# A change to a kernel

A Trainium2 kernel in raw Bass. Each change is traced through the code before it is run; then its result is given, and at the end why.

## The inputs

From the reference program:

~~~python
kernel_name = 'mk_xattn_seq_d4_seqx_r8_5d1ffe'
~~~

The reference program's inputs, by name, type and shape:

~~~text
x: float32 [64, 64, 256]
ctx_2048: float32 [64, 64, 256]
mask_BxS2_bf1: bool [64, 64]
L0_xattn_Wn: float32 [64, 64]
L0_xattn_bn: float32 [64]
L0_xattn_Wm: float32 [64, 64]
L0_xattn_bm: float32 [64]
L0_xattn_Wl: float32 [64, 64]
L0_xattn_bl: float32 [64]
L0_xattn_Wo: float32 [64, 64]
L0_xattn_bo: float32 [64]
L1_xattn_Wq: float32 [256, 256]
L1_xattn_Wk: float32 [256, 256]
L1_xattn_Wv: float32 [256, 256]
L1_xattn_Wo: float32 [256, 256]
L1_xattn_ln_gamma: float32 [256]
L1_xattn_ln_beta: float32 [256]
L1_xattn_gate: float32 [1]
L2_xattn_Wq: float32 [256, 256]
L2_xattn_Wk: float32 [256, 256]
L2_xattn_Wv: float32 [256, 256]
L2_xattn_Wo: float32 [256, 256]
L2_xattn_ln_gamma: float32 [256]
L2_xattn_ln_beta: float32 [256]
L2_xattn_gate: float32 [1]
L3_xattn_w_q: float32 [256, 256]
L3_xattn_w_k: float32 [256, 256]
L3_xattn_w_v: float32 [256, 256]
L3_xattn_w_o: float32 [256, 256]
L3_xattn_alpha: float32 []
~~~

## The kernel

This version passes the check below. Parts that the changes do not touch are left out, as marked.

~~~python
from contextlib import ExitStack
import concourse.bass as bass
from concourse import mybir
F32 = mybir.dt.float32
F32R = mybir.dt.float32r
U8 = mybir.dt.uint8
ALU = mybir.AluOpType
ACT = mybir.ActivationFunctionType
AX_X = mybir.AxisListType.X
P = 128
B, C, D = 64, 64, 256
NH, HD = 16, 16
GB = 8
NG = B // GB
NP = GB // 2
TOK = GB * C
HALF = TOK // 2
NK = D // P
NJ = NH // 2
EPS = 1e-5
VW = HD * 2 + 1
V0W = C + 1
def group_order(front):
    def p(name, i):
        return [("P", name, i)]
    def at(kind, l, *i):
        return [(kind, l, n) for n in i]
    def S(l, i):
        return at("S", l, i)
    def X(l, i):
        return at("X", l, i)
    def T(l, i):
        return at("T", l, i)
    def A(l, i):
        return at("A", l, i)
    def nxt(step):
        return [step] if front else []
    f = front_order() if front else [[]] * 12
    f = [[s] if s else [] for s in f]
    o = [("SC", 0)]
    o += S(0, 0) + S(0, 1) + X(0, 0) + p("K1", 0) + T(0, 0)
    for b in range(2, GB):
        o += S(0, b) + X(0, b - 1) + A(0, b - 2) + T(0, b - 1)
        o += {3: p("K1", 1), 6: p("Q1", 0), 7: X(0, 7) + p("V1", 0)}.get(b, [])
        o += nxt(("ST", b // 2 - 1)) if b % 2 else []
    o += S(1, 0) + A(0, 6) + T(0, 7) + S(1, 1) + X(1, 0) + p("V1", 1) + A(0, 7) + nxt(("ST", 3)) + nxt(("MV", 0))
    o += S(1, 2) + X(1, 1) + p("K2", 0) + S(1, 3) + p("Q1", 1) + T(1, 0) + X(1, 2) + p("K2", 1)
    o += A(1, 0) + S(1, 4) + X(1, 3) + S(1, 5) + T(1, 1) + X(1, 4)
    o += S(1, 6) + A(1, 1) + X(1, 5) + S(1, 7) + T(1, 2) + X(1, 6) + p("V2", 0) + p("AT1", 0)
    o += A(1, 2) + X(1, 7) + p("O1", 0) + T(1, 3) + p("V2", 1) + p("Q2", 0)
    o += A(1, 3) + S(2, 0) + S(2, 1) + X(2, 0) + p("AT1", 1) + p("K3", 0)
    o += S(2, 2) + X(2, 1) + p("O1", 1) + S(2, 3) + T(2, 0) + X(2, 2) + p("K3", 1) + p("Q2", 1)
    o += A(2, 0) + S(2, 4) + X(2, 3) + S(2, 5) + T(2, 1) + X(2, 4)
    o += S(2, 6) + A(2, 1) + X(2, 5) + S(2, 7) + T(2, 2) + X(2, 6) + p("V3", 0) + p("AT2", 0)
    o += A(2, 2) + X(2, 7) + p("O2", 0) + T(2, 3) + p("V3", 1)
    o += A(2, 3) + S(3, 0) + p("AT2", 1) + f[0] + f[1] + p("O2", 1) + X(3, 0) + f[2] + f[3]
    o += S(3, 1) + T(3, 0) + p("XN", 0) + X(3, 1) + f[4] + f[5] + p("XN", 1) + T(3, 1) + p("PV", 0) + f[6] + f[7]
    return o + p("PV", 1) + f[8] + f[9] + f[10] + f[11]
def front_order():
    return [("P", n, i) for n in ("xT", "cT", "nT", "Mn", "Mm", "V0") for i in range(2)]
def prologue_order():
    def p(*names):
        return [("P", n, 0) for n in names]
    f = front_order()
    o = p("W0T") + f[0:2] + [("ST", n) for n in range(NP)] + [("MV", 0)] + p("MS") + f[2:4] + [("NM", 0), ("TG", 0)]
    o += p("Wq1", "Wk1", "Wv1") + f[4:8] + p("Wq2", "Wk2", "Wv2") + [("KB", 1)] + p("Wo3T", "M3", "Wo1", "VW3", "W0")
    o += [("KB", 2)] + p("VB1", "Wo2", "VB2")
    return o + f[8:]
def build(nc, x, ctx_in, mask, w, cst, out):
    ORDER = group_order(True)
    LAST_ORDER = group_order(False)
    PROLOGUE = prologue_order()
    FRONT = front_order()
    SPLIT_WEIGHTS = [s for s in PROLOGUE if s[0] == "P" and s not in FRONT and (s[1][0] == "W" and s[1][1] in "qkv" or s[1] in ("Wo1", "Wo2", "M3", "VW3"))]
    def numbered(order, kind):
        n, at = 0, {}
        for s in order:
            if kind == "A" and s[0] == "A" and s[1] == 0:
                at[s] = n
                n += s[2] % 2
            elif s[0] == kind:
                per = {"T": {1: 2, 2: 2}, "A": {1: 2, 2: 2}}.get(kind, {}).get(s[1], 1)
                at[s] = n
                n += per
        return at, n
    p_at, p_n = numbered(ORDER, "P")
    p_at_last, _ = numbered(LAST_ORDER, "P")
    p_at_pro, p_n_pro = numbered(PROLOGUE, "P")
    s_at, s_n = numbered(ORDER, "S")
    t_at, t_n = numbered(ORDER, "T")
    a_at, a_n = numbered(ORDER, "A")
    assert p_n % 2 == 0 and s_n % 2 == 0 and t_n % 2 == 0 and a_n % 2 == 0
    PRO_FILLS = [(p_n_pro + 7 - i) // 8 for i in range(8)]
    P_BASE = PRO_FILLS[0]
    assert P_BASE == PRO_FILLS[1] > 1
    def p_count(g, step, last):
        if g is None:
            n = p_at_pro[step]
            return n % 8, n // 8 + 1
        n = (p_at_last if last else p_at)[step]
        return n % 2, g * (p_n // 2) + (P_BASE + n // 2 + 1)
    def ring_count(g, n, total):
        fills = g * (total // 2) + (n // 2 + 1)
        return n % 2, fills, g * (total // 2) + (n // 2 + 2)
    with ExitStack() as stack:
        def sb(name, shape, dt=F32):
            return stack.enter_context(nc.sbuf_tensor(name, shape, dt))
        def pair_of(name, shape):
            return sb(name + "_hi", shape, F32R), sb(name + "_lo", shape, F32R)
        def sem(name):
            return stack.enter_context(nc.semaphore(name))
        def bank(name):
            return stack.enter_context(nc.psum_tensor(name, [P, 512], F32))
        const = sb("const", [P, 2 * P + 6])
        ident = const[:, 0:P]
        block = const[:, P:2 * P]
# ... lines 117 to 135 left out
        mask_sum = sb("mask_sum", [P, B // 2])
        mix_col = sb("mix_col", [P, B // 2])
        half_neg = sb("half_neg", [P, 2 * NP])
        x_raw = sb("x_raw", [P, NP, D])
        c_raw = sb("c_raw", [P, NP, D])
        mrow_u8 = sb("mrow_u8", [P, NP, P], U8)
        drop_row = sb("drop_row", [P, NP, P])
        stats = sb("stats", [P, 2 * NP, 6])
        mean_var = sb("mean_var", [P, 2 * NP, 2])
        var_eps = sb("var_eps", [P, 2 * NP])
        rstd = sb("rstd", [P, 2 * NP])
        x_norm = sb("x_norm", [P, NP, D])
        c_norm = sb("c_norm", [P, NP, D])
        mix = sb("mix", [P, NP, P])
        xT = sb("xT", [P, NK, TOK])
        cT = pair_of("cT", [P, NK, TOK])
        nT = pair_of("nT", [P, NK, TOK])
        mn = sb("mn", [P, NP, D])
        mm = sb("mm", [P, NP, D])
        v0 = sb("v0", [P, GB, 2, V0W])
# ... lines 156 to 167 left out
        shifted = sb("shifted", [P, 2, 512])
        wo3T = shifted[:, :, 0:D]
        probs = work[:, 0:4, :]
        probsT = work[:, 4:8, :]
        recip = sb("recip", [P, 2, 8])
        x_scaled = sb("x_scaled", [P, 2, 2, C])
        attn = xT[:].rearrange("t k n -> t (k n)").rearrange("t (p h j d) -> t p h j d", p=NP, h=2, j=NJ)
        attnT = pair_of("attnT", [P, 2, HALF])
        k3T = sb("k3T", [P, NK, TOK])
        v3 = sb("v3", [P, NP, D])
        sums3 = sb("sums3", [P, 2, 2])
        recip3 = sb("recip3", [P, 2, 2])
        probs3 = sb("probs3", [P, NP, 2, C])
# ... lines 181 to 186 left out
        weighted = [bank("weighted0"), bank("weighted1")]
        proj = [bank("proj0"), bank("proj1")] + scores + turned + weighted
        proj_full, proj_free = [sem(f"proj_full{i}") for i in range(8)], [sem(f"proj_free{i}") for i in range(8)]
        scores_full, scores_free = [sem(f"scores_full{i}") for i in range(2)], [sem(f"scores_free{i}") for i in range(2)]
        turned_full, turned_free = [sem(f"turned_full{i}") for i in range(2)], [sem(f"turned_free{i}") for i in range(2)]
        weighted_full, weighted_free = [sem(f"weighted_full{i}") for i in range(2)], [sem(f"weighted_free{i}") for i in range(2)]
# ... lines 193 to 204 left out
        mix_step, mix_ready = sem("mix_step"), sem("mix_ready")
# ... lines 206 to 216 left out
        def w_in(m):
            return m.rearrange("(k p) h -> p k h", p=P)
        @blk.sync
        def _(sp):
            def hold(signal, n):
                sp.wait_ge(signal, n)
                sp.sem_inc(sp_held, 1)
            def load_group(g):
                sp.dma_start(mrow_u8[:].rearrange("r p k -> r (p k)"),
                             m_g[g].unsqueeze(0).broadcast_to([P, TOK])).then_inc(group_loaded, 16)
                sp.dma_start(x_raw[:], x_g[g]).then_inc(group_loaded, 16)
                sp.dma_start(c_raw[:], c_g[g]).then_inc(group_loaded, 16)
            def iteration(g, last):
                if not last:
                    for i in range(2):
                        hold(proj_full[i], g * (p_n // 2) + P_BASE)
                    hold(normed, g + 1)
                    hold(mix_ready, g + 1)
                    load_group(g + 1)
                for q in range(2):
                    i, n = p_count(g, ("P", "PV", q), last)
                    hold(proj_free[i], n)
                    sp.dma_start(y_g[g, q], result[:, 2 * q:2 * q + 2, :]).then_inc(stored, 16)
                sp.wait_ge(stored, 32 * g + 32)
                sp.sem_inc(result_free, 1)
            sp.dma_start(const[:], cst).then_inc(const_loaded, 16)
            sp.dma_start(mask_u8[:], mask.rearrange("(p h) s -> p (h s)", h=2)).then_inc(mask_loaded, 16)
            load_group(0)
            for n in "qkvo":
                sp.dma_start(raw[n + "1"][:], w_in(w[f"L1_xattn_W{n}"])).then_inc(w1_loaded, 16)
            for l in (1, 2):
                for k in range(NK):
                    sp.dma_start(gamma[:, l - 1, k:k + 1], w[f"L{l}_xattn_ln_gamma"][P * k:P * k + P].unsqueeze(1)).then_inc(scales_loaded, 16)
                sp.dma_start(beta_row[:, l - 1, :], w[f"L{l}_xattn_ln_beta"].unsqueeze(0).broadcast_to([P, D])).then_inc(scales_loaded, 16)
                sp.dma_start(gates[:, l - 1:l], w[f"L{l}_xattn_gate"].unsqueeze(0).broadcast_to([P, 1])).then_inc(scales_loaded, 16)
            sp.dma_start(gates[:, 2:3], w["L3_xattn_alpha"].unsqueeze(0).broadcast_to([P, 1])).then_inc(scales_loaded, 16)
            for n in "qkvo":
                sp.dma_start(raw[n + "2"][:], w_in(w[f"L2_xattn_W{n}"])).then_inc(w2_loaded, 16)
            for i, n in enumerate(("bn", "bm", "bl")):
                sp.dma_start(w0_cols[:, i:i + 1], w[f"L0_xattn_{n}"].unsqueeze(1).unsqueeze(0).broadcast_to([2, C, 1])).then_inc(b0_loaded, 16)
            sp.dma_start(bo_row, w["L0_xattn_bo"].unsqueeze(0).broadcast_to([P, C])).then_inc(b0_loaded, 16)
            sp.sem_inc(result_free, 1)
            for i in range(8):
                sp.wait_ge(proj_full[i], PRO_FILLS[i])
            with sp.Fori(0, NG - 1) as g:
                iteration(g, False)
            iteration(NG - 1, True)
        @blk.tensor
        def _(pe):
            def split_product(o, lhs, rhs, first, last):
                (lh, ll), (rh, rl) = lhs, rhs
                pe.matmul(o, lh, rh, start=first, stop=False)
                pe.matmul(o, lh, rl, start=False, stop=False)
                return pe.matmul(o, ll, rh, start=False, stop=last)
            def cut(hl, *index):
                return hl[0][index], hl[1][index]
            ALL = slice(None)
            def features_by_tokens(o, wname, m, operand):
                for k in range(NK):
                    mm_ = split_product(o, cut(wT[wname], ALL, k, slice(P * m, P * m + P)), cut(operand, ALL, k, ALL),
                                        k == 0, k == NK - 1)
                return mm_
            def half_group(o, wname, operand):
                for m in range(NK):
                    mm_ = features_by_tokens(o[:, HALF * m:HALF * m + HALF], wname, m, operand)
                return mm_
            def tokens_by_features(o, operand, wname, p):
                for k in range(NK):
                    mm_ = split_product(o, cut(operand, ALL, k, slice(P * p, P * p + P)), cut(wT[wname], ALL, k, ALL),
                                        k == 0, k == NK - 1)
                return mm_
            def wait_copied(g, last, steps, filling=None):
                base = 0 if g is None else g * (p_n // 2)
                need = {}
                for step in steps:
                    bk, n = p_count(None if g is None else 0, step, last)
                    need[bk] = max(need.get(bk, 0), n)
                if filling:
                    bk, n = p_count(None if g is None else 0, filling, last)
                    need[bk] = max(need.get(bk, 0), n - 1)
                for bk, n in need.items():
                    if n:
                        pe.wait_ge(proj_free[bk], base + n)
            def proj_step(g, step, last):
                _, name, i = step
                bk, n = p_count(g, step, last)
                o = proj[bk]
                used = [("P", "AT" + name[1], i)] if name in ("O1", "O2") else []
                if g is None and name in ("Mn", "Mm", "V0"):
                    used = [("P", "W0" if name == "V0" else "W0T", 0)]
                wait_copied(g, last, used, filling=step)
                if name == "xT":
                    if i == 0 and g is None:
                        pe.wait_ge(group_loaded, 48)
                    elif i == 0:
                        pe.wait_ge(group_loaded, g * 48 + 96)
                    for p in range(NP):
# ... lines 314 to 317 left out
                elif name == "nT":
                    if i == 0:
                        pe.wait_ge(normed, 1 if g is None else g + 2)
                        pe.wait_ge(mix_ready, 1 if g is None else g + 2)
                    for p in range(NP):
                        mm_ = pe.matmul(o[:, P * p:P * p + P], c_norm[:, p, P * i:P * i + P], mix[:, p, :],
# ... lines 324 to 329 left out
                    for q in range(2):
                        for s in range(2):
                            mm_ = pe.matmul(o[:, (2 * q + s) * P:(2 * q + s + 1) * P], c_raw[:, 2 * i + q, P * s:P * s + P],
                                            wv0[:], start=True, stop=True)
                elif name in ("K1", "K2", "K3"):
                    l = int(name[1])
                    mm_ = features_by_tokens(o[:], f"k{l}", i, nT if l < 3 else cT)
                elif name in ("V1", "V2", "V3"):
                    l = int(name[1])
                    for q in range(2):
                        mm_ = tokens_by_features(o[:, D * q:D * q + D], nT if l < 3 else cT, f"v{l}", 2 * i + q)
                elif name in ("Q1", "Q2"):
                    l = int(name[1])
                    pe.wait_ge(state_split, 4 * g + (2 * l - 1 + i))
                    mm_ = half_group(o, f"q{l}", state_hl)
                elif name in ("AT1", "AT2"):
                    for q in range(2):
                        p = 2 * i + q
                        for c in range(2):
                            ba, _, na = ring_count(g, a_at[("A", int(name[2]), p)] + c, a_n)
                            pe.wait_ge(weighted_free[ba], na)
                        for h in range(2):
                            mm_ = pe.transpose(o[:, (2 * q + h) * P:(2 * q + h + 1) * P],
# ... lines 353 to 360 left out
                elif name == "PV":
                    bt, _, nt = ring_count(g, t_at[("T", 3, i)], t_n)
                    pe.wait_ge(turned_free[bt], nt)
                    for q in range(2):
                        p = 2 * i + q
                        mm_ = pe.matmul(o[:, D * q:D * q + D], probsT[:, i, P * q:P * q + P], v3[:, p, :], start=True, stop=True)
                mm_.then_inc(proj_full[bk], 1)
            def weight_step(step):
                name = step[1]
                bk, n = p_count(None, step, False)
                o = proj[bk]
                wait_copied(None, False, {"W0": [("P", "W0T", 0)], "MS": [("P", "W0T", 0)], "VW3": [("P", "Wo3T", 0)]}.get(name, []), filling=step)
                if name == "W0T":
                    pe.wait_ge(const_loaded, 16)
                    pe.wait_ge(w0_ready, 2)
                    pe.wait_ge(mask_ready, 1)
                    for i in range(3):
                        pe.transpose(o[:, P * i:P * i + P], w0_bd[:, i, :], ident)
                    mm_ = pe.transpose(o[:, 3 * P:3 * P + B // 2], mask_f[:], ident[0:B // 2, 0:B // 2])
                elif name == "W0":
                    pe.wait_ge(bl_ready, 1)
                    pe.matmul(o[:, 0:P], bl_wide, w0T[:, 2, :], start=True, stop=True)
                    mm_ = pe.matmul(o[:, P:2 * P], w0_bd[:, 3, :], w0T[:, 2, :], start=True, stop=True)
                elif name == "MS":
                    mm_ = pe.matmul(o[:, 0:B // 2], block, mask_col[:], start=True, stop=True)
                elif name == "Wo3T":
                    pe.wait_ge(w3_loaded, 64)
                    for k in range(NK):
                        for m in range(NK):
                            mm_ = pe.transpose(o[:, D * k + P * m:D * k + P * m + P], raw["o3"][:, m, P * k:P * k + P], ident)
                elif name == "M3":
                    for k in range(NK):
                        for m in range(NK):
                            mm_ = pe.matmul(o[:, D * k:D * k + D], raw["k3"][:, m, P * k:P * k + P], raw["q3"][:, m, :],
                                            start=m == 0, stop=m == NK - 1)
                elif name == "VW3":
                    for k in range(NK):
                        for m in range(NK):
                            mm_ = pe.matmul(o[:, D * k:D * k + D], raw["v3"][:, m, P * k:P * k + P], wo3T[:, m, :],
                                            start=m == 0, stop=m == NK - 1)
                elif name in ("VB1", "VB2"):
                    l = int(name[2])
                    pe.wait_ge(bias_step, 2 * l)
                    for m in range(NK):
                        mm_ = pe.transpose(o[:, P * m:P * m + P], v_bias_wide[:, l - 1, m, :], ident)
                else:
                    which, l = name[1], name[2]
                    if which == "q":
                        pe.wait_ge(w1_loaded if l == "1" else w2_loaded, 64)
                    src = raw[which + l] if which != "o" else o_sorted[int(l) - 1]
                    if which == "o":
                        pe.wait_ge(o_sorted_ready, int(l))
                    for k in range(NK):
                        for m in range(NK):
                            mm_ = pe.transpose(o[:, D * k + P * m:D * k + P * m + P], src[:, m, P * k:P * k + P], ident)
                mm_.then_inc(proj_full[bk], 1)
            def scores_step(g, step, last):
                _, l, i = step
                bk, n, _ = ring_count(g, s_at[step], s_n)
                o = scores[bk]
                pe.wait_ge(scores_free[bk], n)
                if l == 0:
                    if i == 0:
                        for r in range(2):
                            pe.wait_ge(proj_free[r], g * (p_n // 2) + (P_BASE - 1))
                    h = C * (i % 2)
                    for u in range(2):
                        mm_ = pe.matmul(o[:, D * u:D * u + D], mn[h:h + C, i // 2, P * u:P * u + P], mm[h:h + C, i // 2, :],
                                        start=True, stop=True)
                elif l < 3:
                    if i == 0:
# ... lines 432 to 437 left out
                else:
                    wait_copied(g, last, [("P", "O2", i), ("P", "K3", 0), ("P", "K3", 1)])
                    for q in range(2):
                        p = 2 * i + q
# ... lines 442 to 469 left out
            def weighted_step(g, step, last):
                _, l, i = step
                for c in range(2 if l in (1, 2) else 1):
# ... lines 473 to 475 left out
                    if l or i % 2 == 0:
                        pe.wait_ge(weighted_free[bk], n)
                    bt, _, nt = ring_count(g, t_at[("T", l, i)] + c, t_n)
                    pe.wait_ge(turned_free[bt], nt)
                    if l == 0:
                        if i == 0:
                            for r in range(2):
                                pe.wait_ge(proj_free[r], g * (p_n // 2) + P_BASE)
                        for u in range(2):
                            for s in range(2):
                                mm_ = pe.matmul(o[:, (2 * (i % 2) + u) * V0W:(2 * (i % 2) + u + 1) * V0W],
                                                probsT[:, i % 4, D * s + P * u:D * s + P * u + P], v0[:, i, s, :],
                                                start=s == 0, stop=s == 1)
                    else:
# ... lines 490 to 497 left out
                    if l or i % 2:
                        mm_.then_inc(weighted_full[bk], 1)
            def iteration(g, last):
                for step in (LAST_ORDER if last else ORDER):
# ... lines 502 to 516 left out
            for i in range(8):
                pe.wait_ge(proj_free[i], PRO_FILLS[i])
            pe.wait_ge(cleared, 1)
            with pe.Fori(0, NG - 1) as g:
                iteration(g, False)
            iteration(NG - 1, True)
        @blk.scalar
        def _(act):
            def full(g, step, last):
                bk, n = p_count(g, step, last)
                act.wait_ge(proj_full[bk], n)
                return proj[bk], proj_free[bk]
            def proj_step(g, step, last):
                _, name, i = step
                if name == "xT":
                    o, free = full(g, step, last)
                    act.activation(xT[:, i, :], o[:], ACT.Copy).then_inc(free, 1)
                elif name in ("cT", "nT"):
                    o, _ = full(g, step, last)
                    act.activation((cT if name == "cT" else nT)[0][:, i, :], o[:], ACT.Copy).then_inc(ctx_hi, 1)
                elif name in ("Mn", "Mm"):
                    o, free = full(g, step, last)
                    if g is None:
                        act.wait_ge(b0_loaded, 64)
                    dst, col = (mn, 0) if name == "Mn" else (mm, 1)
                    act.activation(dst[:, 2 * i:2 * i + 2, :], o[:].rearrange("c (q t) -> c q t", q=2), ACT.Identity,
                                   bias=w0_cols[:, col:col + 1]).then_inc(free, 1)
                elif name in ("K1", "K2"):
                    o, free = full(g, step, last)
                    l = int(name[1])
                    act.wait_ge(k_spread, 4 * g + (2 * l - 1 + i))
                    act.activation(k_tmp[:, i, :], o[:], ACT.Identity, bias=k_bias[:, l - 1, i:i + 1]).then_inc(free, 1)
                elif name in ("V1", "V2"):
                    o, free = full(g, step, last)
                    act.sem_inc(act_held, 1)
                    for q in range(2):
                        for h in range(2):
                            rows = slice(C * h, C * h + C)
                            ins = act.activation(v2[int(name[1]) - 1][rows, 2 * i + q, :, h, 0:VW - 1],
                                                 o[rows, D * q:D * q + D].rearrange("k (j v) -> k j v", j=NJ), ACT.Copy,
                                                 scale=mask_col[rows, bass.ds(NP * g + (2 * i + q), 1)])
                    ins.then_inc(free, 1)
                elif name == "K3":
                    o, free = full(g, step, last)
                    act.activation(k3T[:, i, :], o[:], ACT.Copy).then_inc(free, 1)
                elif name == "V3":
                    o, free = full(g, step, last)
                    act.activation(v3[:, 2 * i:2 * i + 2, :], o[:].rearrange("s (q h) -> s q h", q=2), ACT.Copy).then_inc(free, 1)
                elif name in ("Q1", "Q2"):
                    o, free = full(g, step, last)
                    for q in range(2):
                        ins = act.activation(qe[:, :, 4 * i:4 * i + 4, q, :], o[:].rearrange("p (k b t) -> p k b t", k=NK, t=C),
                                             ACT.Identity, scale=parity[:, q:q + 1])
                    ins.then_inc(free, 1)
                elif name in ("AT1", "AT2"):
                    o, _ = full(g, step, last)
                    act.activation(attnT[0][:].rearrange("f q (b t) -> f q b t", t=C),
                                   o[:].rearrange("f (b q t) -> f q b t", q=2, t=C), ACT.Copy).then_inc(attn_hi, 1)
                elif name == "XN":
                    o, free = full(g, step, last)
                    if i == 0:
                        act.wait_ge(result_free, g + 1)
                    act.activation(result[:, 2 * i:2 * i + 2, :], o[:].rearrange("s (q h) -> s q h", q=2), ACT.Copy).then_inc(free, 1)
# ... lines 580 to 596 left out
            def turn_step(g, step):
                _, l, i = step
                for c in range(2 if l in (1, 2) else 1):
                    bk, n, _ = ring_count(g, t_at[step] + c, t_n)
                    act.wait_ge(turned_full[bk], n)
                    slot = i % 4 if l == 0 else 2 * (i % 2) + c if l < 3 else i
                    width = 512 if l < 3 else D
                    act.activation(probsT[:, slot, 0:width], turned[bk][:, 0:width], ACT.Copy).then_inc(turned_free[bk], 1)
            def weight_step(step):
                name = step[1]
                if name in ("W0T", "W0", "MS", "VB1", "VB2"):
                    return
                o, free = full(None, step, False)
                v = o[:].rearrange("h (k m) -> h k m", k=NK)
                if name == "Wo3T":
                    act.activation(wo3T, v, ACT.Identity, scale=gates[:, 2:3]).then_inc(free, 1)
                elif name == "M3":
                    act.activation(wT["k3"][0][:], v, ACT.Copy, scale=D ** -0.5).then_inc(w_hi, 1)
                elif name == "VW3":
                    act.activation(wT["v3"][0][:], v, ACT.Copy).then_inc(w_hi, 1)
                else:
                    which, l = name[1], int(name[2])
                    if which == "o":
                        act.activation(wT[which + name[2]][0][:], v, ACT.Identity, scale=tgates[:, l - 1:l]).then_inc(w_hi, 1)
                    elif which == "q":
                        act.activation(wT[which + name[2]][0][:], v, ACT.Copy).then_inc(w_hi, 1)
                    else:
                        for k in range(NK):
                            ins = act.activation(wT[which + name[2]][0][:, k, :], v[:, k, :], ACT.Identity,
                                                 scale=gamma[:, l - 1, k:k + 1])
                        ins.then_inc(w_hi, 1)
            def iteration(g, last):
                for step in (LAST_ORDER if last else ORDER):
                    if step[0] == "P":
                        proj_step(g, step, last)
                    elif step[0] == "X":
                        exp_step(g, step)
                    elif step[0] == "T":
                        turn_step(g, step)
            for i, n in enumerate(("Wn", "Wm", "Wo", "Wl")):
                act.dma_start(w0_raw[:, i, :], w[f"L0_xattn_{n}"].unsqueeze(0).broadcast_to([2, C, C])).then_inc(w0_loaded, 16)
            for step in PROLOGUE:
                if step in FRONT:
# ... lines 640 to 646 left out
            with act.Fori(0, NG - 1) as g:
                iteration(g, False)
            iteration(NG - 1, True)
        @blk.vector
        def _(dve):
            def full(g, step, last):
                bk, n = p_count(g, step, last)
                dve.wait_ge(proj_full[bk], n)
                return proj[bk], proj_free[bk], n
            def split_state(g, h, nth):
                half = slice(HALF * h, HALF * h + HALF)
                dve.tensor_copy(state_hl[0][:], state[:, :, half]).then_inc(state_hi, 1)
                dve.wait_ge(state_hi, 4 * g + (nth + 1))
                dve.tensor_tensor(state_hl[1][:], state[:, :, half], state_hl[0][:].bitcast(F32),
                                  ALU.subtract).then_inc(state_split, 1)
            def proj_step(g, step, last):
                _, name, i = step
                if name == "V0":
                    o, free, _ = full(g, step, last)
                    for q in range(2):
                        b = 4 * i + 2 * q
                        ins = dve.tensor_tensor(v0[:, b:b + 2, :, 0:C].rearrange("k b s c -> k s b c"),
                                                o[:, D * q:D * q + D].rearrange("k (s b c) -> k s b c", s=2, b=2),
                                                v0_bias[:].unsqueeze(1).broadcast_to([P, 2, 2, C]), ALU.add)
                    ins.then_inc(free, 1)
                elif name in ("cT", "nT"):
                    o, free, _ = full(g, step, last)
                    hi, lo = cT if name == "cT" else nT
                    n = 2 * (name == "nT") + i + 1
                    dve.wait_ge(ctx_hi, n if g is None else 4 * g + (4 + n))
                    dve.tensor_tensor(lo[:, i, :], o[:], hi[:, i, :].bitcast(F32), ALU.subtract).then_inc(free, 1)
                elif name in ("AT1", "AT2"):
                    o, free, _ = full(g, step, last)
                    dve.wait_ge(attn_hi, 4 * g + (2 * int(name[2]) - 1 + i))
                    dve.tensor_tensor(attnT[1][:].rearrange("f q (b t) -> f q b t", t=C),
                                      o[:].rearrange("f (b q t) -> f q b t", q=2, t=C),
                                      attnT[0][:].bitcast(F32).rearrange("f q (b t) -> f q b t", t=C),
                                      ALU.subtract).then_inc(free, 1)
                elif name in ("O1", "O2"):
                    o, free, n = full(g, step, last)
                    l = int(name[1])
                    for k in range(NK):
                        half = state[:, k, HALF * i:HALF * i + HALF]
                        ins = dve.scalar_tensor_tensor(out=half, in0=o[:, HALF * k:HALF * k + HALF], scalar=o_bias[:, l - 1, k:k + 1],
                                                       in1=half, op0=ALU.add, op1=ALU.add)
                    ins.then_inc(free, 1)
                    if name == "O1":
                        dve.wait_ge(free, n)
                        split_state(g, i, 2 + i)
                elif name == "PV":
                    o, free, _ = full(g, step, last)
                    bx, nx = p_count(g, ("P", "XN", i), last)
                    dve.wait_ge(proj_free[bx], nx)
                    r = result[:, 2 * i:2 * i + 2, :]
                    dve.tensor_tensor(r, o[:].rearrange("s (q h) -> s q h", q=2), r, ALU.add).then_inc(free, 1)
# ... lines 702 to 780 left out
            def stats_step(g, p):
                if p == 0:
                    dve.wait_ge(group_loaded, 48 if g is None else 48 * g + 96)
                for t, src in ((p, x_raw), (NP + p, c_raw)):
                    ins = dve.bn_stats(stats[:, t, :], src[:, p, :])
                ins.then_inc(stats_ready, 1)
            def moments_step(g):
                dve.wait_ge(stats_ready, NP if g is None else NP * g + 2 * NP)
                dve.sem_inc(dve_held, 1)
                for t in range(2 * NP):
                    ins = dve.bn_aggr(mean_var[:, t, :], stats[:, t, :])
                ins.then_inc(mv_ready, 1)
            def sum_columns(g):
                for dst in v2:
                    for h in range(2):
                        rows = slice(C * h, C * h + C)
                        ins = dve.tensor_copy(dst[rows, :, :, h, VW - 1],
                                              mask_col[rows, bass.ds(NP * g, NP)].unsqueeze(2).broadcast_to([C, NP, NJ]))
                ins.then_inc(sum_columns_ready, 1)
            def weight_step(step):
                name = step[1]
                if name == "Wo3T":
                    return
                o, free, n = full(None, step, False)
                if name == "W0T":
                    dve.tensor_copy(mask_col[:], o[:, 3 * P:3 * P + B // 2])
                    dve.tensor_copy(w0T[:], o[:, 0:3 * P].rearrange("a (i b) -> a i b", i=3)).then_inc(free, 1)
                elif name == "W0":
                    dve.tensor_tensor(v0_bias[:], o[:, 0:P].rearrange("k (h c) -> k h c", h=2),
                                      bo_row.unsqueeze(1).broadcast_to([P, 2, C]), ALU.add)
                    dve.tensor_copy(wv0[:], o[:, P:2 * P]).then_inc(free, 1)
                elif name == "MS":
                    dve.tensor_scalar(mask_sum[:], o[:, 0:B // 2], 0.5, None, ALU.max).then_inc(free, 1)
                    dve.wait_ge(free, n)
                    dve.reciprocal(mix_col[:], mask_sum[:]).then_inc(mask_sum_ready, 1)
                    dve.wait_ge(mask_sum_ready, 1)
                    dve.tensor_tensor(mix_col[:], mix_col[:], mask_col[:], ALU.mult).then_inc(mix_col_ready, 1)
                    dve.wait_ge(mix_col_ready, 1)
                elif name in ("VB1", "VB2"):
                    l = int(name[2])
                    dve.tensor_tensor(bias_product[:], raw[f"o{l}"][:], o[:, 0:D].unsqueeze(1).broadcast_to([P, NK, D]),
                                      ALU.mult).then_inc(free, 1)
                    dve.wait_ge(free, n)
                    dve.reduce_sum(o_bias[:, l - 1, :], bias_product[:], AX_X).then_inc(o_bias_ready, 1)
                    dve.wait_ge(o_bias_ready, 2 * l - 1)
                    dve.tensor_scalar(o_bias[:, l - 1, :], o_bias[:, l - 1, :], tgates[:, l - 1:l], None,
                                      ALU.mult).then_inc(o_bias_ready, 1)
                else:
                    v = o[:].rearrange("h (k m) -> h k m", k=NK)
                    key = {"M3": "k3", "VW3": "v3"}.get(name, name[1:])
                    hi, lo = wT[key]
                    dve.wait_ge(w_hi, SPLIT_WEIGHTS.index(step) + 1)
                    for k in range(NK):
                        if name[1] in "kv":
                            scalar = gamma[:, int(name[2]) - 1, k:k + 1]
                        else:
                            scalar = D ** -0.5 if name == "M3" else tgates[:, int(name[2]) - 1:int(name[2])] if name[1] == "o" else 1.0
                        ins = dve.scalar_tensor_tensor(out=lo[:, k, :], in0=v[:, k, :], scalar=scalar, in1=hi[:, k, :].bitcast(F32),
                                                       op0=ALU.mult, op1=ALU.subtract)
                    ins.then_inc(free, 1)
# ... lines 841 to 852 left out
                    elif step[0] == "MV":
                        moments_step(g)
                    elif step[0] == "SC":
                        sum_columns(g)
            def normalise_rows():
                dve.wait_ge(rstd_ready, 1)
                for t in list(range(NP, 2 * NP)) + list(range(NP)):
                    src, dst = (x_raw, x_norm) if t < NP else (c_raw, c_norm)
                    ins = dve.tensor_scalar(dst[:, t % NP, :], src[:, t % NP, :], mean_var[:, t, 0:1], rstd[:, t:t + 1],
                                            ALU.subtract, ALU.mult)
                ins.then_inc(normed, 1)
            def bias_columns(l):
                for n, bias in ((2 * l - 2, k_bias), (2 * l - 1, v_bias)):
                    dve.wait_ge(kv_ready, n + 1)
                    ins = dve.reduce_sum(bias[:, l - 1, :], kv_product[:, n], AX_X)
                ins.then_inc(bias_step, 1)
                dve.wait_ge(bias_step, 2 * l - 1)
                dve.tensor_copy(v_bias_wide[:, l - 1], v_bias[:, l - 1, :].unsqueeze(2).broadcast_to([P, NK, P])).then_inc(bias_step, 1)
            dve.memset(w0_bd, 0.0).then_inc(w0_ready, 1)
            dve.wait_ge(mask_loaded, 16)
# ... lines 873 to 879 left out
            for step in PROLOGUE:
# ... lines 881 to 890 left out
                elif step[0] == "TG":
                    dve.wait_ge(b0_loaded, 64)
                    dve.tensor_copy(bl_wide, w0_cols[:, 2:3].broadcast_to([P, P])).then_inc(bl_ready, 1)
                    dve.wait_ge(tanh_ready, 1)
                elif step[0] == "KB":
# ... lines 896 to 900 left out
        def _(pool):
            def hold(signal, n):
                pool.wait_ge(signal, n)
                pool.sem_inc(pool_held, 1)
            def spread_keys(g, l, last):
                for i in range(NK):
                    bk, n = p_count(g, ("P", f"K{l}", i), last)
                    pool.wait_ge(proj_free[bk], n)
                    each = [P, GB, 4, C]
                    pool.tensor_tensor(kbd[l - 1][:, i], k_tmp[:, i, :].rearrange("p (b s) -> p b s", s=C).unsqueeze(2).broadcast_to(each),
                                       own_slot.unsqueeze(1).unsqueeze(3).broadcast_to(each), ALU.mult).then_inc(k_spread, 1)
            def deviations(nth):
                hold(mv_ready, nth)
                pool.tensor_scalar(var_eps[:], mean_var[:, :, 1], EPS, None, ALU.add).then_inc(ve_ready, 1)
                pool.wait_ge(ve_ready, nth)
                pool.tensor_tensor(rstd[:], var_eps[:], half_neg[:], ALU.pow).then_inc(rstd_ready, 1)
            def front(g):
                nth = 1 if g is None else g + 2
                hold(group_loaded, 48 * nth)
                pairs = slice(0, NP) if g is None else bass.ds(NP * g + NP, NP)
                each = [P, NP, P]
                if g is None:
                    w0T_bank, n = p_count(None, ("P", "W0T", 0), False)
                    hold(proj_free[w0T_bank], n)
                pool.tensor_scalar(drop_row[:], mrow_u8[:], -1.0, 1.0, ALU.mult, ALU.add).then_inc(mix_step, 1)
                pool.tensor_tensor(mix[:], ident.unsqueeze(1).broadcast_to(each),
                                   mask_col[:, pairs].unsqueeze(2).broadcast_to(each), ALU.mult).then_inc(mix_step, 1)
                if g is None:
                    deviations(nth)
                if g is None:
                    hold(mix_col_ready, 1)
                hold(mix_step, 4 * nth - 2)
                pool.tensor_tensor(drop_row[:], drop_row[:], mix_col[:, pairs].unsqueeze(2).broadcast_to(each),
                                   ALU.mult).then_inc(mix_step, 1)
                pool.wait_ge(mix_step, 4 * nth - 1)
                pool.tensor_tensor(drop_row[:], drop_row[:], block.unsqueeze(1).broadcast_to(each),
                                   ALU.mult).then_inc(mix_step, 1)
                pool.wait_ge(mix_step, 4 * nth)
                pool.tensor_tensor(mix[:], drop_row[:], mix[:], ALU.add).then_inc(mix_ready, 1)
                if g is None:
                    return
                deviations(nth)
                hold(rstd_ready, nth)
                for t in list(range(NP, 2 * NP)) + list(range(NP)):
                    src, dst = (x_raw, x_norm) if t < NP else (c_raw, c_norm)
# ... lines 946 to 948 left out
            for t in (v2[0], v2[1], probs3):
                pool.memset(t[:], 0.0)
            pool.memset(v0[:, :, :, C], 1.0).then_inc(cleared, 1)
            for n in "qkvo":
                pool.dma_start(raw[n + "3"][:], w_in(w[f"L3_xattn_w_{n}"])).then_inc(w3_loaded, 16)
            pool.memset(half_neg[:], -0.5).then_inc(half_ready, 1)
            pool.wait_ge(half_ready, 1)
            front(None)
            pool.wait_ge(scales_loaded, 9 * 16)
            for l, loaded in ((1, w1_loaded), (2, w2_loaded)):
                hold(loaded, 64)
# ... lines 960 to 963 left out
                for n, name in enumerate("kv"):
                    pool.tensor_tensor(kv_product[:, 2 * l - 2 + n], raw[f"{name}{l}"][:],
                                       beta_row[:, l - 1, :].unsqueeze(1).broadcast_to([P, NK, D]), ALU.mult).then_inc(kv_ready, 1)
            pool.sem_inc(k_spread, 2)
            with pool.Fori(0, NG - 1) as g:
# ... lines 969 to 973 left out
_WEIGHTS = ['L0_xattn_Wn', 'L0_xattn_bn', 'L0_xattn_Wm', 'L0_xattn_bm', 'L0_xattn_Wl', 'L0_xattn_bl', 'L0_xattn_Wo',
# ... lines 975 to 978 left out
def kernel(**inputs):
# ... lines 980 to 985 left out
    def dram(name, a):
        a = _np.ascontiguousarray(a)
        arrays[f"in_{name}_dram"] = a
        return nc.dram_tensor(f"in_{name}_dram", a.shape, _mybir.dt.from_np(a.dtype), kind="ExternalInput").ap()
# ... lines 990 to 998 left out
    y = nc.dram_tensor("out_0_dram", (B, C, D), F32, kind="ExternalOutput").ap()
# ... lines 1000 to 1003 left out
~~~

## The check

Each version is built for the chip and then run in the instruction-level simulator with its race detector on. The run must end, and the outputs must be finite and agree with the reference within bounds. A version can fail by a data race, a semaphore race, a deadlock, NaN or inf, wrong values, a read of memory that it has not written, or a refusal by the build. The simulator fills memory that was never written with NaN and refuses most reads of bytes that still belong to an earlier tile. The race detector takes semaphore waits and drains, with what follows from them, as order. Queue order serves between TensorE's matmuls and transposes, except in the row-tile case below; on another engine it does not order a compute instruction's write after an earlier compute instruction's read, whatever the distance. It also counts as data races, when nothing orders them, two engines on one PSUM bank and 32-partition quadrant, reads included; two matmuls from different row tiles of one tiling mode into one bank and quadrant; and two Pool instructions in which different Q7 cores both read or both write the same 16 partitions, the cores being counted from each operand's start partition. A wait on an engine's compute instruction covers its earlier compute instructions. Most reads of SBUF or PSUM bytes last written under another tensor's name are refused, padding included.

## Change 1, to the kernel above

~~~diff
--- before.py
+++ after.py
@@ -35,27 +35,27 @@
         return at("A", l, i)
     def nxt(step):
         return [step] if front else []
-    f = front_order() if front else [[]] * 12
-    f = [[s] if s else [] for s in f]
+    def f(name, i):
+        return nxt(("P", name, i))
     o = [("SC", 0)]
     o += S(0, 0) + S(0, 1) + X(0, 0) + p("K1", 0) + T(0, 0)
     for b in range(2, GB):
-        o += S(0, b) + X(0, b - 1) + A(0, b - 2) + T(0, b - 1)
-        o += {3: p("K1", 1), 6: p("Q1", 0), 7: X(0, 7) + p("V1", 0)}.get(b, [])
+        o += S(0, b) + (X(0, b - 1) if b < 7 else []) + A(0, b - 2) + T(0, b - 1)
+        o += {3: p("K1", 1), 6: X(0, 6) + p("Q1", 0), 7: X(0, 7) + p("V1", 0)}.get(b, [])
         o += nxt(("ST", b // 2 - 1)) if b % 2 else []
     o += S(1, 0) + A(0, 6) + T(0, 7) + S(1, 1) + X(1, 0) + p("V1", 1) + A(0, 7) + nxt(("ST", 3)) + nxt(("MV", 0))
     o += S(1, 2) + X(1, 1) + p("K2", 0) + S(1, 3) + p("Q1", 1) + T(1, 0) + X(1, 2) + p("K2", 1)
     o += A(1, 0) + S(1, 4) + X(1, 3) + S(1, 5) + T(1, 1) + X(1, 4)
-    o += S(1, 6) + A(1, 1) + X(1, 5) + S(1, 7) + T(1, 2) + X(1, 6) + p("V2", 0) + p("AT1", 0)
-    o += A(1, 2) + X(1, 7) + p("O1", 0) + T(1, 3) + p("V2", 1) + p("Q2", 0)
-    o += A(1, 3) + S(2, 0) + S(2, 1) + X(2, 0) + p("AT1", 1) + p("K3", 0)
-    o += S(2, 2) + X(2, 1) + p("O1", 1) + S(2, 3) + T(2, 0) + X(2, 2) + p("K3", 1) + p("Q2", 1)
-    o += A(2, 0) + S(2, 4) + X(2, 3) + S(2, 5) + T(2, 1) + X(2, 4)
-    o += S(2, 6) + A(2, 1) + X(2, 5) + S(2, 7) + T(2, 2) + X(2, 6) + p("V3", 0) + p("AT2", 0)
-    o += A(2, 2) + X(2, 7) + p("O2", 0) + T(2, 3) + p("V3", 1)
-    o += A(2, 3) + S(3, 0) + p("AT2", 1) + f[0] + f[1] + p("O2", 1) + X(3, 0) + f[2] + f[3]
-    o += S(3, 1) + T(3, 0) + p("XN", 0) + X(3, 1) + f[4] + f[5] + p("XN", 1) + T(3, 1) + p("PV", 0) + f[6] + f[7]
-    return o + p("PV", 1) + f[8] + f[9] + f[10] + f[11]
+    o += S(1, 6) + A(1, 1) + X(1, 5) + S(1, 7) + T(1, 2) + X(1, 6) + p("K3", 0) + p("AT1", 0)
+    o += A(1, 2) + X(1, 7) + p("O1", 0) + T(1, 3) + p("V2", 0)
+    o += A(1, 3) + p("Q2", 0) + p("V2", 1) + S(2, 0) + S(2, 1) + X(2, 0) + p("AT1", 1) + p("K3", 1)
+    o += S(2, 2) + X(2, 1) + p("O1", 1) + S(2, 3) + T(2, 0) + X(2, 2) + p("V3", 0)
+    o += A(2, 0) + p("Q2", 1) + X(2, 3) + p("V3", 1) + S(2, 4) + S(2, 5) + T(2, 1) + X(2, 4)
+    o += S(2, 6) + A(2, 1) + X(2, 5) + S(2, 7) + T(2, 2) + X(2, 6) + f("Mn", 0) + p("AT2", 0)
+    o += A(2, 2) + X(2, 7) + p("O2", 0) + T(2, 3) + f("Mn", 1)
+    o += A(2, 3) + S(3, 0) + f("xT", 0) + f("xT", 1) + X(3, 0) + p("AT2", 1) + f("Mm", 0) + f("cT", 0) + f("cT", 1)
+    o += p("O2", 1) + f("nT", 0) + f("nT", 1) + p("XN", 0) + T(3, 0) + S(3, 1) + X(3, 1) + f("Mm", 1)
+    return o + p("PV", 0) + p("XN", 1) + f("V0", 0) + T(3, 1) + f("V0", 1) + p("PV", 1)
 def front_order():
     return [("P", n, i) for n in ("xT", "cT", "nT", "Mn", "Mm", "V0") for i in range(2)]
 def prologue_order():
@@ -66,6 +66,7 @@
     o += p("Wq1", "Wk1", "Wv1") + f[4:8] + p("Wq2", "Wk2", "Wv2") + [("KB", 1)] + p("Wo3T", "M3", "Wo1", "VW3", "W0")
     o += [("KB", 2)] + p("VB1", "Wo2", "VB2")
     return o + f[8:]
+RING = {"xT": "A", "cT": "A", "nT": "A"}
 def build(nc, x, ctx_in, mask, w, cst, out):
     ORDER = group_order(True)
     LAST_ORDER = group_order(False)
@@ -78,14 +79,15 @@
             if kind == "A" and s[0] == "A" and s[1] == 0:
                 at[s] = n
                 n += s[2] % 2
-            elif s[0] == kind:
+            elif (RING.get(s[1], "P") if s[0] == "P" else s[0]) == kind:
                 per = {"T": {1: 2, 2: 2}, "A": {1: 2, 2: 2}}.get(kind, {}).get(s[1], 1)
                 at[s] = n
                 n += per
         return at, n
     p_at, p_n = numbered(ORDER, "P")
     p_at_last, _ = numbered(LAST_ORDER, "P")
-    p_at_pro, p_n_pro = numbered(PROLOGUE, "P")
+    pro_steps = [s for s in PROLOGUE if s[0] == "P"]
+    p_at_pro, p_n_pro = {s: n for n, s in enumerate(pro_steps)}, len(pro_steps)
     s_at, s_n = numbered(ORDER, "S")
     t_at, t_n = numbered(ORDER, "T")
     a_at, a_n = numbered(ORDER, "A")
@@ -139,13 +141,13 @@
         x_raw = sb("x_raw", [P, NP, D])
         c_raw = sb("c_raw", [P, NP, D])
         mrow_u8 = sb("mrow_u8", [P, NP, P], U8)
-        drop_row = sb("drop_row", [P, NP, P])
         stats = sb("stats", [P, 2 * NP, 6])
         mean_var = sb("mean_var", [P, 2 * NP, 2])
         var_eps = sb("var_eps", [P, 2 * NP])
         rstd = sb("rstd", [P, 2 * NP])
         x_norm = sb("x_norm", [P, NP, D])
         c_norm = sb("c_norm", [P, NP, D])
+        drop_row = c_norm[:, 0:2, :].rearrange("r a (p k) -> r (a p) k", k=P)
         mix = sb("mix", [P, NP, P])
         xT = sb("xT", [P, NK, TOK])
         cT = pair_of("cT", [P, NK, TOK])
@@ -171,7 +173,7 @@
         probsT = work[:, 4:8, :]
         recip = sb("recip", [P, 2, 8])
         x_scaled = sb("x_scaled", [P, 2, 2, C])
-        attn = xT[:].rearrange("t k n -> t (k n)").rearrange("t (p h j d) -> t p h j d", p=NP, h=2, j=NJ)
+        attn = sb("attn", [P, NP, 2, NJ, HD])
         attnT = pair_of("attnT", [P, 2, HALF])
         k3T = sb("k3T", [P, NK, TOK])
         v3 = sb("v3", [P, NP, D])
@@ -297,14 +299,32 @@
                 for bk, n in need.items():
                     if n:
                         pe.wait_ge(proj_free[bk], base + n)
+            def wait_front(name, g):
+                for i in range(2):
+                    step = ("P", name, i)
+                    if name in RING:
+                        bk, n, _ = ring_count(0, a_at[step], a_n)
+                        n, per = n + 1 - a_n // 2, a_n // 2
+                        if n > 0:
+                            pe.wait_ge(weighted_free[bk], g * per + n)
+                    else:
+                        bk, n = p_count(0, step, False)
+                        n, per = n - p_n // 2, p_n // 2
+                        if n > 0:
+                            pe.wait_ge(proj_free[bk], g * per + n)
             def proj_step(g, step, last):
                 _, name, i = step
-                bk, n = p_count(g, step, last)
-                o = proj[bk]
+                if g is not None and name in RING:
+                    bk, n, _ = ring_count(g, a_at[step], a_n)
+                    o, signal = weighted[bk], weighted_full[bk]
+                    pe.wait_ge(weighted_free[bk], n)
+                else:
+                    bk, n = p_count(g, step, last)
+                    o, signal = proj[bk], proj_full[bk]
                 used = [("P", "AT" + name[1], i)] if name in ("O1", "O2") else []
                 if g is None and name in ("Mn", "Mm", "V0"):
                     used = [("P", "W0" if name == "V0" else "W0T", 0)]
-                wait_copied(g, last, used, filling=step)
+                wait_copied(g, last, used, filling=None if g is not None and name in RING else step)
                 if name == "xT":
                     if i == 0 and g is None:
                         pe.wait_ge(group_loaded, 48)
@@ -333,6 +353,8 @@
                                             wv0[:], start=True, stop=True)
                 elif name in ("K1", "K2", "K3"):
                     l = int(name[1])
+                    if name == "K1" and i == 0:
+                        wait_front("nT", g)
                     mm_ = features_by_tokens(o[:], f"k{l}", i, nT if l < 3 else cT)
                 elif name in ("V1", "V2", "V3"):
                     l = int(name[1])
@@ -364,7 +386,7 @@
                     for q in range(2):
                         p = 2 * i + q
                         mm_ = pe.matmul(o[:, D * q:D * q + D], probsT[:, i, P * q:P * q + P], v3[:, p, :], start=True, stop=True)
-                mm_.then_inc(proj_full[bk], 1)
+                mm_.then_inc(signal, 1)
             def weight_step(step):
                 name = step[1]
                 bk, n = p_count(None, step, False)
@@ -421,8 +443,8 @@
                 pe.wait_ge(scores_free[bk], n)
                 if l == 0:
                     if i == 0:
-                        for r in range(2):
-                            pe.wait_ge(proj_free[r], g * (p_n // 2) + (P_BASE - 1))
+                        wait_front("Mn", g)
+                        wait_front("Mm", g)
                     h = C * (i % 2)
                     for u in range(2):
                         mm_ = pe.matmul(o[:, D * u:D * u + D], mn[h:h + C, i // 2, P * u:P * u + P], mm[h:h + C, i // 2, :],
@@ -479,8 +501,7 @@
                     pe.wait_ge(turned_free[bt], nt)
                     if l == 0:
                         if i == 0:
-                            for r in range(2):
-                                pe.wait_ge(proj_free[r], g * (p_n // 2) + P_BASE)
+                            wait_front("V0", g)
                         for u in range(2):
                             for s in range(2):
                                 mm_ = pe.matmul(o[:, (2 * (i % 2) + u) * V0W:(2 * (i % 2) + u + 1) * V0W],
@@ -523,6 +544,10 @@
         @blk.scalar
         def _(act):
             def full(g, step, last):
+                if g is not None and step[1] in RING:
+                    bk, n, _ = ring_count(g, a_at[step], a_n)
+                    act.wait_ge(weighted_full[bk], n)
+                    return weighted[bk], weighted_free[bk]
                 bk, n = p_count(g, step, last)
                 act.wait_ge(proj_full[bk], n)
                 return proj[bk], proj_free[bk]
@@ -650,6 +675,10 @@
         @blk.vector
         def _(dve):
             def full(g, step, last):
+                if g is not None and step[1] in RING:
+                    bk, n, released = ring_count(g, a_at[step], a_n)
+                    dve.wait_ge(weighted_full[bk], n)
+                    return weighted[bk], weighted_free[bk], released
                 bk, n = p_count(g, step, last)
                 dve.wait_ge(proj_full[bk], n)
                 return proj[bk], proj_free[bk], n
@@ -856,7 +885,9 @@
                         sum_columns(g)
             def normalise_rows():
                 dve.wait_ge(rstd_ready, 1)
-                for t in list(range(NP, 2 * NP)) + list(range(NP)):
+                for t in range(2 * NP):
+                    if t == NP:
+                        dve.wait_ge(mix_ready, 1)
                     src, dst = (x_raw, x_norm) if t < NP else (c_raw, c_norm)
                     ins = dve.tensor_scalar(dst[:, t % NP, :], src[:, t % NP, :], mean_var[:, t, 0:1], rstd[:, t:t + 1],
                                             ALU.subtract, ALU.mult)
@@ -922,7 +953,7 @@
                 if g is None:
                     w0T_bank, n = p_count(None, ("P", "W0T", 0), False)
                     hold(proj_free[w0T_bank], n)
-                pool.tensor_scalar(drop_row[:], mrow_u8[:], -1.0, 1.0, ALU.mult, ALU.add).then_inc(mix_step, 1)
+                pool.tensor_scalar(drop_row, mrow_u8[:], -1.0, 1.0, ALU.mult, ALU.add).then_inc(mix_step, 1)
                 pool.tensor_tensor(mix[:], ident.unsqueeze(1).broadcast_to(each),
                                    mask_col[:, pairs].unsqueeze(2).broadcast_to(each), ALU.mult).then_inc(mix_step, 1)
                 if g is None:
@@ -930,13 +961,13 @@
                 if g is None:
                     hold(mix_col_ready, 1)
                 hold(mix_step, 4 * nth - 2)
-                pool.tensor_tensor(drop_row[:], drop_row[:], mix_col[:, pairs].unsqueeze(2).broadcast_to(each),
+                pool.tensor_tensor(drop_row, drop_row, mix_col[:, pairs].unsqueeze(2).broadcast_to(each),
                                    ALU.mult).then_inc(mix_step, 1)
                 pool.wait_ge(mix_step, 4 * nth - 1)
-                pool.tensor_tensor(drop_row[:], drop_row[:], block.unsqueeze(1).broadcast_to(each),
+                pool.tensor_tensor(drop_row, drop_row, block.unsqueeze(1).broadcast_to(each),
                                    ALU.mult).then_inc(mix_step, 1)
                 pool.wait_ge(mix_step, 4 * nth)
-                pool.tensor_tensor(mix[:], drop_row[:], mix[:], ALU.add).then_inc(mix_ready, 1)
+                pool.tensor_tensor(mix[:], drop_row, mix[:], ALU.add).then_inc(mix_ready, 1)
                 if g is None:
                     return
                 deviations(nth)
~~~

### Trace

1. Hunks in order.
- `group_order`: the front steps become named `f(name, i)`. `Mn` moves into layer 2; `xT`, `cT`, `nT` surround `AT2 1` and `O2 1`; `K3`, `V2`, `V3`, `Q2` and `XN` shift, as do X(0,6) and X(2,3).
- `RING`, `numbered`, `p_at_pro`: in the loop `xT`, `cT`, `nT` are counted on the two `weighted` banks; the prologue keeps `proj`.
- `drop_row` becomes a view of `c_norm`; `attn` gets its own 4 KiB per partition instead of bytes of `xT`.
- PE: `wait_front`, ring selection in `proj_step`, `signal`, and waits at K1, S(0,0), A(0,0).
- ACT and DVE `full`: ring selection.
- `normalise_rows`: x rows first, with a `mix_ready` wait before the c rows.
- Pool: `drop_row` used without `[:]`.

2. Counts. The A ring has 4 entries for layer 0, 8 each for layers 1 and 2, so indices 0 to 19; then xT 20, 21, cT 22, 23, nT 24, 25. `a_n` = 26, 13 fills per bank. The P ring runs: K1 0,1; Q1 2; V1 3,4; K2 5; Q1 6; K2 7; K3 8; AT1 9; O1 10; V2 11; Q2 12; V2 13; AT1 14; K3 15; O1 16; V3 17; Q2 18; V3 19; Mn 20; AT2 21; O2 22; Mn 23; AT2 24; Mm 25; O2 26; XN 27; Mm 28; PV 29; XN 30; V0 31, 32; PV 33. `p_n` = 34, 17 per bank; both even. The prologue has 28 P steps, so fills are 4,4,4,4,3,3,3,3 and `P_BASE` = 4. The parity asserts hold.

3. Weighted ring handover. xT0 waits `weighted_free[0]` at 13g+11, the release of A(2,3)'s first half (index 18: 9+2 = 11). ACT frees xT at 13g+12, and cT0 (index 22) waits 13g+12. nT0 is fill 13g+13, released at 13g+14, which is the next group's first requirement 13(g+1)+1. ACT and DVE both increment this semaphore, but each fill waits for the preceding release, so the increments are ordered. For cT and nT, ACT reads the bank, increments `ctx_hi`, and DVE waits on `ctx_hi` before reading and freeing. No bank conflict or semaphore race arises. The last group has no front steps, and indices 0 to 19 are the same there.

4. `wait_front`. For nT: 13+1-13 = 1, so K1 waits 13g+1 on both banks, exactly the previous group's nT releases. cT precedes nT on DVE, so K3 and V3 are covered too. For Mn0: 4+10+1-17 = -2; Mn1: -1; Mm0: 0; all skipped. Does S(0,0) then read `mn` unordered? Mm1 gives 4+14+1-17 = 2, so bank 0 is waited at 17g+2. Its increment is ACT's, after Mn0, Mn1 and Mm0 in ACT order, and a wait on an engine's compute instruction covers its earlier compute instructions. V0 gives 3 on bank 1 and 4 on bank 0, the exact DVE releases. At g = 0 these values are already met by the prologue waits, which ask 4 on both banks.

5. `drop_row` over `c_norm`. `c_norm[:, 0:2, :]` is [128,2,256], viewed as [128,4,128], contiguous and under the same tensor name. Can Pool overwrite `c_norm` while PE nT reads it? Pool first holds `group_loaded`; SP loads only after `proj_full[i] >= 17g+4`, fills made by V0 1 and PV 1, both after nT on PE. That closes it. Inside `front`, the final `mix` add reads `drop_row`, and c rows are written after `hold(rstd_ready, nth)`. The pow that signals it follows the add on Pool, so the read is covered. In the prologue DVE waits `mix_ready` 1 before c rows; Pool needs only `mix_col_ready` (from MS, before NM) and `mv_ready` for it, so no cycle appears.

6. `attn` and `xT`. AT2 1 now reads `attn` after ACT may have overwritten `xT`; the separate buffer removes that conflict. Layer 2's `attn` writes follow `weighted_full` of A(2,·), which PE issues after AT1 1. Space grows by 4 KiB minus 2 KiB; the total cannot be formed from the printed lines.

7. Moved steps. Q2 0 stays before O1 1, so the second `split_state` does not overwrite an unread `state_hl`; O1 1's `proj_full` covers Q2 0. Q2 1 stays between S(2,3) and S(2,4). AT2 1 follows O2 0, so `attnT` is free. cT is refilled after V3 1 and K3 1 in PE order, and nT after V2 1. X(0,6) follows S(0,6). XN1 precedes PV1, whose DVE add waits for XN1. PE PV0 needs only T(3,0), placed before it.

8. Moved reads of the next group's inputs. Formerly xT's `pe.wait_ge(group_loaded, g * 48 + 96)` and nT's `pe.wait_ge(normed, ... g + 2)` both preceded Mn. Now Mn 0 at index 20, Mn 1 and Mm 0 come before nT's waits. Is their operand ready? The operand lines of Mn and Mm are left out. For `x_raw`, DVE's `stats_step` waits `group_loaded` in layer 0 and later DVE releases reach PE, so that is ordered. For `x_norm`, the writer is Pool's `front(g)`. Its loop body is also left out: if `front(g)` lies before `spread_keys(g, 2)`, the layer 2 `k_spread` dependence covers the normalisation before Mn; if it lies after, nothing printed orders it.

9. Signs on that question. `MV` is placed just before K2, which suits a Pool sequence of layer 1 spread, front, layer 2 spread, and `normalise_rows` was put in x-first order as Mn's early place would want. These are hints, not proof. The prologue is unaffected, since nT still precedes Mn there.

10. Weighing. The ring arithmetic, the alias and the moved waits all close. The riskiest new access is Mn 0's read of the next group's normalised rows before PE's own `normed` wait. No printed line shows it unordered, and a layer 2 `k_spread` wait would close it. The forecast is a pass, with a data race on that read as the main alternative.

Verdict before the run: it passes the check (chance of passing: 60 in 100).

### Result

The version passed the check.

## Why change 1 passed

A near version failed with a data race:

~~~text
RaceCondition: Single-core race (core 0)
WRITE(xT) without proper synchronization with prior op READ(xT) which is PE instruction #556, but this WRITE is only synchronized with PE instructions through #555.
Prior Instruction I-1039 :  PE Matmult wait:S[weighted_free1]>=R[PE_tmp_793] out=[dt.float32@proj0_set:[[512, 128], [1, 128]]] in=[dt.float32@const_set:[[262, 128], [1, 128]], dt.float32@xT_set+512:[[1024, 128], [1, 128]]] start_tensor_calc=True stop_tensor_calc=True is_transpose=True tile_size=(128, 128) tile_position=(0, 0) 
[cut]
~~~

From that version to this one (the hunks that bear on the fault; 5 others are left out):

~~~diff
--- before.py
+++ after.py
@@ -174,5 +174,5 @@
         recip = sb("recip", [P, 2, 8])
         x_scaled = sb("x_scaled", [P, 2, 2, C])
-        attn = xT[:].rearrange("t k n -> t (k n)").rearrange("t (p h j d) -> t p h j d", p=NP, h=2, j=NJ)
+        attn = sb("attn", [P, NP, 2, NJ, HD])
         attnT = pair_of("attnT", [P, 2, HALF])
         k3T = sb("k3T", [P, NK, TOK])
~~~

The weak place is the move of `f("xT", 1)` ahead of `p("AT2", 1)`. `xT` is [P, 2, 512], so ACT's copy into `xT[:, 1, :]` writes elements 512 to 1023. Under the old alias, `attn` for p = 2 and 3 occupied the same elements, and `AT2 1` still had to transpose them.

The near version kept `attn = xT[:].rearrange(...)` with this order. Its message names a PE transpose reading `xT_set+512` into `proj0`: p = 2, h = 0, and `AT2 1` is P index 24, bank 0. The write is ordered only through PE #555, likely the last instruction of `xT 1`, while the read is #556. The message does not print the writer; it is likely ACT's `xT 1` copy, which waits only for its own fill. `xT 0` writes elements 0 to 511, which `AT2 0` had already read.

`attn = sb("attn", [P, NP, 2, NJ, HD])` removes the shared bytes. In the kernel before the change the alias was safe because `p("AT2", 1)` preceded `f[0] + f[1]`, so the fill ACT waited for came after the transposes on PE.

The deciding rule is the check's: a write needs an ordering wait after another engine's earlier read of the same bytes. Without it a chip could transpose next-group data; not run.

The trace in hindsight. The forecast was right. Step 6 decided it: the separate `attn` removes the conflict with `xT`.

Step 5, "Pool needs only `mix_col_ready`": it also waits on `group_loaded`, `proj_free[w0T_bank]`, `half_ready`, `ve_ready` and `mix_step`. Also in step 5, "fills made by V0 1 and PV 1" holds from g = 1 on; at g = 0 the fourth fills of banks 0 and 1 are the prologue's `Mm 0` and `Mm 1`, which also follow `nT` on PE.

Step 7, "PE PV0 needs only T(3,0)": `wait_copied` also waits for the bank it fills.

Step 9, "x-first order as Mn's early place would want": `normalise_rows` serves the prologue; x goes first because `drop_row` occupies `c_norm` until `mix_ready`.

Steps 8 and 9 rested on left-out Mn lines and Pool's loop body. The pass settles that doubt for the checker, and the unformed space total. The ring counts in steps 2 to 4 recount correctly.

To carry over. When a reordering moves a buffer's refill ahead of a step, check every alias of that buffer element by element for reads still to come in that step.
